# A change to a kernel

A Trainium2 kernel in Tile for eight cores. Each change is traced through the code before it is run; then its result is given, and at the end why.

## The kernel

This version passes the check below. Parts that the changes do not touch are left out, as marked.

~~~python
import ml_dtypes
import numpy as np
from concourse import mybir
BF = mybir.dt.bfloat16
F32 = mybir.dt.float32
F16 = mybir.dt.float16
I32 = mybir.dt.int32
ALU = mybir.AluOpType
ACT = mybir.ActivationFunctionType
AX = mybir.AxisListType
STEPS = (372, 186, 93)
# ... lines 12 to 18 stand in the diff
def _consts():
    p = np.arange(128)
    t8, bp = (p // 8) % 8, p % 8
    cols = {}
    cols["ident"] = np.eye(128)
    cols["i2"] = (p[:, None] % 64 == np.arange(64)[None]).astype(float)
    cols["m8t"] = (t8[:, None] == np.arange(8)[None]).astype(float)
    cols["m8"] = (bp[:, None] == np.arange(8)[None]).astype(float)
    h = p // 64
    c = np.arange(64)
    ct, cb, ch = c // 16, (c // 2) % 8, c % 2
    cols["spair"] = 0.5 * ((t8[:, None] // 2 == ct) & (bp[:, None] == cb) & (h[:, None] == ch))
    c = np.arange(128)
    ct, cb, ch = c // 16, (c // 2) % 8, c % 2
# ... lines 33 to 50 left out
def _body(tc, nc, ins, outs, cst, ps):
    V, S, G, T = nc.vector, nc.scalar, nc.gpsimd, nc.tensor
# ... lines 53 to 56 left out
    def K(name, rows=128):
        o, n = off[name]
        return ct[0:rows, o : o + n]
    NXT = 47
# ... lines 61 to 69 left out
        xv = x[:, 0:368, :].rearrange("b (k t) e -> b t k e", t=8)
# ... lines 71 to 91 left out
    G.dma_start(out=ct[:], in_=cd[:, :])
# ... lines 93 to 95 left out
    G.dma_start(out=wd[:], in_=ins["L0_tok_W_dbc"][:, 0:1, :].rearrange("l c e -> c l e"))
    G.dma_start(out=wt[:], in_=ins["L0_tok_W_dt"][:, :, :].rearrange("l e c -> c l e"))
    for h in range(2):
        G.dma_start(out=brow[64 * h : 64 * h + 1, :, :], in_=ins["L0_tok_b_dt"][:, :].unsqueeze(0))
# ... lines 100 to 105 left out
        for i, nm in enumerate(("L0_attn_Lambda_re", "L0_attn_Lambda_im")):
            nc.sync.dma_start(out=prm[64 * h : 64 * h + 64, i : i + 1], in_=ins[nm][:].unsqueeze(1))
        nc.sync.dma_start(out=prm[64 * h : 64 * h + 64, 2:3], in_=ins["L0_attn_log_step"][:, :])
    bt = cst.tile([64, 64, 2], BF, name="bt")
    cc = cst.tile([64, 64, 2], BF, name="cc")
    dd = cst.tile([64, 1], BF, name="dd")
    rw = cst.tile([32, 64], BF, name="rw")
    w1 = cst.tile([65, 512], BF, name="w1")
    w2 = cst.tile([128, 4, 64], BF, name="w2")
    b2w = cst.tile([32, 64], BF, name="b2w")
    rwt = cst.tile([65, 32], BF, name="rwt")
# ... lines 117 to 123 left out
    nc.sync.dma_start(out=w2[:], in_=ins["L0_ffn_W2"][:, :, :].flatten_outer_dims().rearrange("(c p) d -> p c d", p=128))
    nc.sync.dma_start(out=b2w[:], in_=ins["L0_ffn_b2"][:, :])
    ident = K("ident")
    i2 = K("i2")
    def psu():
        return ps.tile([128, 512], F32, name="u", bufs=2)
    def psm():
        return ps.tile([128, 512], F32, name="misc")
    sc = cst.tile([128, 16], F32, name="sc")
    ang = cst.tile([128, 2, 96], F32, name="ang")
# ... lines 134 to 147 stand in the diff
    G.tensor_copy(out=bdf[:], in_=bd[:])
    abf = mp.tile([128, 3, 64], BF, name="abf")
    HS = (slice(0, 64), slice(64, 128))
    S.activation(out=abf[:].rearrange("p l n -> p (l n)"), in_=al[:].rearrange("p l n -> p (l n)"), func=ACT.Exp)
    W = []
    def wu_piece(eng, wu, l, e0, e1):
        eng.tensor_tensor(
            out=wu[:, e0:e1, :],
            in0=abf[:, l, :].unsqueeze(1).to_broadcast([128, e1 - e0, 64]),
            in1=i2[:, e0:e1].unsqueeze(2).to_broadcast([128, e1 - e0, 64]),
            op=ALU.mult,
        )
# ... lines 160 to 183 stand in the diff
    add = sch.add
    E = mybir.EngineType
    groups = [((0, 256, "HA"), (256, 512, "HB")), ((0, 512, "H1"),), ((0, 512, "H2"),)]
    blk = [[dict() for _ in range(n)] for n in nblk]
    mt = [dict(), dict(), dict()]
    xav = [dict(), dict(), dict()]
    stepop = [dict(), dict(), dict()]
    brel = [dict(), dict(), dict()]
    aops = [dict(), dict(), dict()]
    ublk = [[dict() for _ in range((s + UB[l] - 1) // UB[l])] for l, s in enumerate(STEPS)]
    def xload(k0):
        ks = range(k0, min(k0 + 2, NXT))
        n = 64 * len(ks)
        st = {}
        def pe():
            st["p"] = psm()
            for i, k in enumerate(ks):
# ... lines 201 to 209 stand in the diff
    def ufront(l, kb):
        wu, w2b, wbc, dup = W[l]
        ub = UB[l]
# ... lines 213 to 219 stand in the diff
        if kb >= NU[l]:
            war = [stepop[l][ub * (kb - NU[l] + 1) - 2]]
        if kb >= 2:
            war.append(aops[l][kb - 2])
        xdep = [o for k in subs for o in xav[l][k]]
# ... lines 225 to 231 stand in the diff
            B["sp"] = wk.tile([128, 128], F32, name="sp", bufs=3)
            S.activation(out=B["sp"][:, 0:N], in_=B["p"][:, 0:N], func=ACT.Abs)
        def exp_():
            S.activation(out=B["sp"][:, 0:N], in_=B["sp"][:, 0:N], func=ACT.Exp, scale=-1.0)
        def ln_():
            S.activation(out=B["sp"][:, 0:N], in_=B["sp"][:, 0:N], func=ACT.Ln, bias=1.0)
        def dT_():
            B["dT"] = wk.tile([128, N], BF, name=f"dT{l}")
# ... lines 240 to 246 stand in the diff
                T.matmul(B["pu"][HS[1 - i], 0:N], lhsT=i2[hs, :], rhs=B["dT"][hs], start=True, stop=True)
        def dTs_():
            B["dTs"] = wk.tile([128, N], BF, name=f"dTs{l}")
            S.activation(out=B["dTs"][:], in_=B["pu"][:, 0:N], func=ACT.Copy)
        o1 = add("PM", N * 1.03, xdep + war, pe1, vt, acquire="misc", ni=8)
        oa = add("A", 51 + N * 0.834, [o1], abs_, vt)
        oe = add("A", 94 + N * 0.834, [oa], exp_, vt)
        ol = add("A", 94 + N * 0.834, [oe], ln_, vt)
        od = add("V", 68 + N * 1.04, [ol], dT_, vt - 20, release="misc")
        B["dxT_op"] = add("G", 135 + N * 2, [od], dxT_, vt - 20)
# ... lines 257 to 263 left out
        for g in range(ng):
# ... lines 265 to 272 left out
            def ex(g=g):
                S.activation(
                    out=B["a"][:, :, ne * g : ne * g + ne].rearrange("p c e -> p e c"),
                    in_=B[f"u{g}"][:].rearrange("p (e c) -> p e c", e=ne),
                    func=ACT.Exp,
                    scale=-1.0,
                )
            v = vt + sc_ * g / 2
            o = add("PS", 133, [ots] + wuop[l] + ([last] if last else []), lambda f=u1: f(0), v, acquire="u", ni=2 * ne)
            o = add("PS", 133, [o], lambda f=u1: f(ne // 2), v, ni=2 * ne)
            last = o
            ox_ = add("A", 478, [o], ex, v, release="u")
        aops[l][kb] = ox_
    def sfront(l, k):
# ... lines 287 to 293 stand in the diff
        ns = NS[l]
        war = [stepop[l][8 * (k - ns + 1) - 1], brel[l][k - ns]] if k >= ns else []
        c2 = B["c2"] = ct2[l][k % ns]
# ... lines 297 to 312 stand in the diff
                    out=c2[hs, :, :, h],
                    in_=B["p"][hs, 0:64].rearrange("p (t b) -> p t b", b=8),
                    func=ACT.Copy,
                    scale=0.5 if l < 2 else 1.0,
                )
        def cb_():
            junk = wk.tile([128, 64], BF, name="junk")
            B["cb"] = wk.tile([128, 1], F32, name=f"cb{l}")
            V.scalar_tensor_tensor(
                out=junk[:], in0=B["rw"][:, 0, :], scalar=1.0, in1=B["rw"][:, 1, :], op0=ALU.mult, op1=ALU.mult, accum_out=B["cb"][:]
            )
        def Bd_():
            B["Bd"] = wk.tile([128, 8, 64], BF, name=f"Bd{l}", bufs=ns)
            G.tensor_mul(
                out=B["Bd"][:],
                in0=B["rw"][:, 0:1, :].to_broadcast([128, 8, 64]),
                in1=K("m8t").unsqueeze(2).to_broadcast([128, 8, 64]),
            )
        def dxd_():
            B["dxd"] = wk.tile([128, 8, 64], BF, name=f"dxd{l}", bufs=ns)
            G.tensor_mul(
                out=B["dxd"][:],
                in0=B["rw"][:, 2:3, :].to_broadcast([128, 8, 64]),
                in1=K("m8").unsqueeze(2).to_broadcast([128, 8, 64]),
# ... lines 337 to 358 stand in the diff
        vt = sc_ * t + 60 * l
        B = blk[l][k]
        t1 = t + 1
        k1 = t1 // UB[l]
        if t1 >= STEPS[l]:
            return
        mb = MB[l]
        r1 = t1 % UB[l]
        ng = len(groups[l])
        outs_ = []
        for gi, (lo, hi, tag) in enumerate(groups[l]):
            key = (t, gi)
            n = hi - lo
            st = {}
            def outer(lo=lo, hi=hi, tag=tag, st=st):
                st["H"] = H = ps.tile([128, 512], F32, name=tag)
                for hs in HS:
                    T.matmul(
# ... lines 377 to 381 left out
                        skip_group_check=True,
# ... lines 383 to 386 left out
            def mul(lo=lo, hi=hi, st=st, gi=gi):
                if (t1 % 2 == 0 or t1 == 1) and gi == 0:
                    mt[l][t1 // 2] = wk.tile([128, 2, 512], BF, name=f"m{l}", bufs=mb)
# ... lines 390 to 410 left out
        stepop[l][t] = outs_[-1]
    def burst(l, k):
        lo8, hi = 8 * k, min(8 * k + 8, STEPS[l])
        sc_ = 2**l
        vt = sc_ * (hi + 2)
        B = blk[l][k]
        n = 64 if l < 2 else 128
        ops = B["ops"]
        def c():
            y = B["y"] = ps.tile([128, 512], F32, name="y")
            T.matmul(
# ... lines 422 to 427 stand in the diff
                for q in range(4):
                    T.matmul(
                        y[:, co + 4 * q : co + 4 * q + 4],
                        lhsT=mt[l][t // 2][:, t % 2, 128 * q : 128 * q + 128],
                        rhs=B["c2"][:, i, 2 * q : 2 * q + 2, :].rearrange("p a b -> p (a b)"),
                        start=False,
                        stop=t == hi - 1 and q == 3,
# ... lines 435 to 441 stand in the diff
            def ev():
                for h, hs in enumerate(HS):
                    src = B["y"][hs, 0:64].rearrange("p (t q a b) -> p t q a b", q=4, a=2, b=2)[:, 0:nt, :, h, :]
                    dst = xT[l + 1][hs, 32 * k : 32 * k + 8 * nt].rearrange("p (t q b) -> p t q b", q=4, b=2)
                    S.activation(out=dst, in_=src, func=ACT.Copy)
# ... lines 447 to 466 stand in the diff
        S.activation(out=dl, in_=prm[:, 2:3], func=ACT.Exp)
    def trig_r():
        V.tensor_copy(out=sc[:, 0:2], in_=prm[:, 0:2])
        V.tensor_mul(out=thn, in0=lim, in1=dl)
        V.tensor_scalar(out=ang[:, 1, :], in0=K("tt"), scalar1=thn, scalar2=1.0 / (2.0 * np.pi), op0=ALU.mult, op1=ALU.mult)
        V.tensor_scalar(out=ang[:, 0, :], in0=ang[:, 1, :], scalar1=0.25, scalar2=None, op0=ALU.add)
        V.tensor_copy(out=angi[:], in_=ang[:])
        V.tensor_tensor(out=ang[:], in0=ang[:], in1=angi[:], op=ALU.subtract)
    def trig_sin():
        S.activation(out=r_, in_=lre, func=ACT.Exp, scale=dl)
# ... lines 477 to 489 stand in the diff
                if (t + 1) % UB[l] == 0 and t + 1 < STEPS[l]:
# ... lines 491 to 500 stand in the diff
    LAT = {"PM": 250.0, "PS": 250.0, "PC": 250.0, "V": 140.0, "A": 190.0, "G": 190.0}
    SAME = {"PM": 0.0, "PS": 0.0, "PC": 0.0, "V": 70.0, "A": 140.0, "G": 70.0}
    PE = ("PM", "PS", "PC")
    def __init__(self):
        self.ops = []
        self.locks = {"misc": [0.0], "u": [0.0, 0.0], "y": [0.0]}
    def add(self, eng, dur, deps, emit, vt, acquire=None, release=None, ni=0, crit=False):
        o = _Op(eng, dur, deps, emit, vt, acquire, release, len(self.ops), ni)
        o.crit = crit
        self.ops.append(o)
        return o
    def run(self):
        free = {k: 0.0 for k in self.LAT}
        pe, mode, slots, block = 0.0, 0, 0, 0.0
# ... lines 515 to 523 left out
        while left:
# ... lines 525 to 548 left out
            fin = st + o.dur
# ... lines 550 to 565 left out
            if o.release:
                self.locks[o.release].append(fin + self.LAT[o.eng])
            for s in o.succ:
                s.n -= 1
                same = s.eng == o.eng or (s.eng in self.PE and o.eng in self.PE)
                s.ready = max(s.ready, fin + (self.SAME if same else self.LAT)[o.eng])
                if s.n == 0:
                    avail.append(s)
class _Op:
    def __init__(self, eng, dur, deps, emit, vt, acquire, release, idx, ni):
# ... lines 576 to 769 stand in the diff
~~~

## The check

Each version is built for the chip and then run in the instruction-level simulator with its race detector on. The run must end, and the outputs must be finite and agree with the reference within bounds. A version can fail by a data race, a semaphore race, a deadlock, NaN or inf, wrong values, a read of memory that it has not written, or a refusal by the build. The simulator fills memory that was never written with NaN and refuses most reads of bytes that still belong to an earlier tile. Tile gives a tile its slot at its first write; tiles of one tag take their slots in the order in which the code first writes them, while other ready work may be reordered; a deadlock over slots is found when the kernel is built. The race detector takes semaphore waits and drains, with what follows from them, as order. Queue order serves between TensorE's matmuls and transposes, except in the row-tile case below; on another engine it does not order a compute instruction's write after an earlier compute instruction's read, whatever the distance. It also counts as data races, when nothing orders them, two engines on one PSUM bank and 32-partition quadrant, reads included; two matmuls from different row tiles of one tiling mode into one bank and quadrant; and two Pool instructions in which different Q7 cores both read or both write the same 16 partitions, the cores being counted from each operand's start partition. A wait on an engine's compute instruction covers its earlier compute instructions. Most reads of SBUF or PSUM bytes last written under another tensor's name are refused, padding included.

## Change 1, to the kernel above

~~~diff
--- before.py
+++ after.py
@@ -12,7 +12,8 @@
 UB = (16, 8, 8)
 NU = (3, 2, 2)
 NS = (4, 2, 2)
-MB = (8, 6, 6)
+GATE = 60
+MB = (7, 5, 5)
 TWO_PI = 6.2831850
 def input_shard_spec():
     return {"x": (("core_a", "core_b", "hbm"), None, None)}
@@ -134,14 +135,14 @@
     angi = cst.tile([128, 2, 96], I32, name="angi")
     trig = cst.tile([128, 2, 96], F32, name="trig")
     cosT, sinT = trig[:, 0, :], trig[:, 1, :]
-    x3 = cst.tile([128, 12, 128], F32, name="x3")
+    ob = cst.tile([128, 12, 64], BF, name="ob")
     with tc.issue_after(pre0.ins):
         with tc.sbuf_pool(name="wk", bufs=2) as wk, tc.sbuf_pool(name="mp", bufs=1) as mp:
             _main(**{k: v for k, v in locals().items()})
         with tc.sbuf_pool(name="fp", bufs=1, reuse_waits="tile") as fp:
-            _final(tc, nc, ins, outs, fp, ps, V, S, G, T, K, ident, i2, psu, psm, sc, cosT, sinT, bt, cc, dd, rw, rwt, w1, w2, b2w, x3)
+            _gather(tc, nc, outs, fp, ob)
 def _main(tc, nc, ins, outs, mp, wk, ps, V, S, G, T, K, xr, al, wr, wd, wt, bd, brow, prm, ang, angi, bt, cc, dd, rw, w1, w2, b2w, rwt,
-          ident, i2, psu, psm, sc, trig, NXT, x3, **_):
+          ident, i2, psu, psm, sc, trig, NXT, ob, **_):
     lre, lim, dl, r_, thn = (sc[:, i : i + 1] for i in range(5))
     cosT, sinT = trig[:, 0, :], trig[:, 1, :]
     bdf = mp.tile([128, 3], F32, name="bdf")
@@ -160,24 +161,29 @@
     for l in range(3):
         wu = mp.tile([128, 64, 64], BF, name=f"wu{l}")
         wall = mp.tile([128, 192], BF, name=f"wall{l}")
-        dup = mp.tile([128, 64], BF, name=f"dup{l}")
+        dup = mp.tile([128, 128], BF, name=f"dup{l}")
         p = psm()
         for hs in HS:
             T.matmul(p[hs, 0:64], lhsT=wd[:, l, :], rhs=wt[:, l, :], start=True, stop=True)
         for hs in HS:
             T.matmul(p[hs, 64:192], lhsT=wr[:, l, :], rhs=ident, start=True, stop=True)
         V.tensor_copy(out=wall[:], in_=p[:, 0:192])
-        V.tensor_scalar(out=dup[:], in0=i2, scalar1=bdf[:, l : l + 1], scalar2=None, op0=ALU.mult)
+        V.tensor_scalar(
+            out=dup[:].rearrange("p (b e) -> p b e", b=2), in0=i2.unsqueeze(1).to_broadcast([128, 2, 64]),
+            scalar1=bdf[:, l : l + 1], scalar2=0.5 if l < 2 else 1.0, op0=ALU.mult, op1=ALU.mult,
+        )
         if l == 0:
             wu_piece(V, wu, 0, 0, 40)
             wu_piece(G, wu, 0, 40, 64)
         W.append((wu, wall[:, 0:64], wall[:, 64:192], dup))
-    xT = [mp.tile([128, n * 64], BF, name=f"xT{l}") for l, n in enumerate((48, 24, 12))]
-    for l, n in enumerate((376, 186, 93)):
+    xT = [None] + [mp.tile([128, n * 64], BF, name=f"xT{l}") for l, n in ((1, 24), (2, 12))]
+    x0t = {}
+    for l, n in ((1, 186), (2, 93)):
         V.memset(xT[l][:, 8 * n :], 0.0)
     ct2 = [[mp.tile([128, 8, 8, 2], BF, name=f"ct2{l}_{i}") for i in range(NS[l])] for l in range(3)]
+    xd = [[mp.tile([128, 8, 8, 2], BF, name=f"xd{l}_{i}") for i in range(NS[l])] for l in range(3)]
     for l in range(3):
-        for tl in ct2[l]:
+        for tl in ct2[l] + xd[l]:
             V.memset(tl[:], 0.0)
     nblk = [(s + 7) // 8 for s in STEPS]
     sch = Sched()
@@ -201,9 +207,13 @@
                 for hs in HS:
                     T.matmul(st["p"][hs, 64 * i : 64 * i + 64], lhsT=xr[hs, k, :], rhs=i2[hs, :], start=True, stop=True)
         def ev():
-            S.activation(out=xT[0][:, 64 * k0 : 64 * k0 + n], in_=st["p"][:, 0:n], func=ACT.Copy)
+            x0t[k0 // 2] = xt = wk.tile([128, 128], BF, name="xT0", bufs=4)
+            if n < 128:
+                V.memset(xt[:, n:], 0.0)
+            S.activation(out=xt[:, 0:n], in_=st["p"][:, 0:n], func=ACT.Copy)
         vt = 8 * k0 - 40
-        o = add("PM", 66, [], pe, vt, acquire="misc", ni=8)
+        war = [brel[0][k0 - 7]] if k0 >= 8 else []
+        o = add("PM", 66, war, pe, vt, acquire="misc", ni=8)
         o = add("A", 158, [o], ev, vt, release="misc")
         for k in ks:
             xav[0][k] = [o]
@@ -213,7 +223,7 @@
         N = 8 * ub
         sc_ = 2**l
         vt = sc_ * ub * kb - 14
-        xb = xT[l][:, N * kb : N * kb + N]
+        xv = lambda: x0t[kb][:] if l == 0 else xT[l][:, N * kb : N * kb + N]
         B = ublk[l][kb]
         subs = [k for k in range(kb * ub // 8, (kb + 1) * ub // 8) if k < nblk[l]]
         war = []
@@ -225,7 +235,7 @@
         def pe1():
             p = B["p"] = psm()
             for i, hs in enumerate(HS):
-                T.matmul(p[hs, 0:N], lhsT=w2b[hs], rhs=xb[hs], start=True, stop=False, skip_group_check=True)
+                T.matmul(p[hs, 0:N], lhsT=w2b[hs], rhs=xv()[hs], start=True, stop=False, skip_group_check=True)
             for hs in HS:
                 T.matmul(p[hs, 0:N], lhsT=brow[hs, l, :], rhs=K("ones")[hs, 0:N], start=False, stop=True, skip_group_check=True)
         def abs_():
@@ -240,7 +250,7 @@
             V.scalar_tensor_tensor(out=B["dT"][:], in0=B["p"][:, 0:N], scalar=0.0, in1=B["sp"][:, 0:N], op0=ALU.max, op1=ALU.add)
         def dxT_():
             B["dxT"] = wk.tile([128, N], BF, name=f"dxT{l}")
-            G.tensor_mul(out=B["dxT"][:], in0=B["dT"][:], in1=xb)
+            G.tensor_mul(out=B["dxT"][:], in0=B["dT"][:], in1=xv())
         def swap_():
             B["pu"] = psu()
             for i, hs in enumerate(HS):
@@ -287,7 +297,7 @@
         wu, w2b, wbc, dup = W[l]
         sc_ = 2**l
         vt = sc_ * 8 * k - 12
-        xb = xT[l][:, 64 * k : 64 * k + 64]
+        xv = lambda: x0t[k // 2][:, 64 * (k % 2) : 64 * (k % 2) + 64] if l == 0 else xT[l][:, 64 * k : 64 * k + 64]
         B = blk[l][k]
         kb, r = divmod(k, UB[l] // 8)
         U = ublk[l][kb]
@@ -297,16 +307,14 @@
         def pe2():
             p = B["p"] = psm()
             for hs in HS:
-                T.matmul(p[hs, 64:192], lhsT=xb[hs], rhs=wbc[hs, :], start=True, stop=True)
+                T.matmul(p[hs, 64:192], lhsT=xv()[hs], rhs=wbc[hs, :], start=True, stop=True)
             for hs in HS:
                 T.matmul(p[hs, 192:256], lhsT=U["dxT"][hs, 64 * r : 64 * r + 64], rhs=i2[hs, :], start=True, stop=True)
             for hs in HS:
-                T.matmul(p[hs, 256:320], lhsT=xb[hs], rhs=dup[hs], start=True, stop=True)
-            for hs in HS:
-                T.matmul(p[hs, 0:64], lhsT=wbc[hs, 64:128], rhs=xb[hs], start=True, stop=True)
+                T.matmul(p[hs, 0:64], lhsT=wbc[hs, 64:128], rhs=xv()[hs], start=True, stop=True)
         def rw_():
-            B["rw"] = wk.tile([128, 4, 64], BF, name=f"rw{l}", bufs=ns)
-            S.activation(out=B["rw"][:].rearrange("p a e -> p (a e)"), in_=B["p"][:, 64:320], func=ACT.Copy)
+            B["rw"] = wk.tile([128, 3, 64], BF, name=f"rw{l}", bufs=ns)
+            S.activation(out=B["rw"][:].rearrange("p a e -> p (a e)"), in_=B["p"][:, 64:256], func=ACT.Copy)
         def c2_():
             for h, hs in enumerate(HS):
                 S.activation(
@@ -337,22 +345,21 @@
             )
         def w_():
             B["w"] = wk.tile([128, 2, 64], BF, name=f"w{l}", bufs=ns)
-            V.scalar_tensor_tensor(
-                out=B["w"][:],
-                in0=B["rw"][:, 2:3, :].to_broadcast([128, 2, 64]),
-                scalar=B["cb"][:],
-                in1=B["rw"][:, 3:4, :].to_broadcast([128, 2, 64]),
-                op0=ALU.mult,
-                op1=ALU.add,
+            G.tensor_scalar(
+                out=B["w"][:], in0=B["rw"][:, 2:3, :].to_broadcast([128, 2, 64]), scalar1=B["cb"][:], scalar2=None, op0=ALU.mult
             )
-        o1 = add("PM", 170, xav[l][k] + war + [U["dxT_op"]], pe2, vt, acquire="misc", ni=16)
-        orw = add("A", 264, [o1], rw_, vt)
+        def xd_():
+            for h, hs in enumerate(HS):
+                G.tensor_copy(out=xd[l][k % ns][hs, :, :, h], in_=xv()[hs].rearrange("p (t b) -> p t b", b=8))
+        o1 = add("PM", 137, xav[l][k] + war + [U["dxT_op"]], pe2, vt, acquire="misc", ni=12)
+        orw = add("A", 211, [o1], rw_, vt)
         oc = add("A", 160, [o1, orw], c2_, vt, release="misc")
         oB = add("G", 995, [orw], Bd_, vt)
         oD = add("G", 995, [orw], dxd_, vt)
         ocb = add("V", 135, [orw], cb_, vt + 10)
-        ow = add("V", 196, [ocb], w_, vt + 10)
-        B["ops"] = dict(Bd=oB, dxd=oD, w=ow, c2=oc)
+        ow = add("G", 500, [ocb], w_, vt + 10)
+        ox = add("G", 352, xav[l][k] + war, xd_, vt + 10)
+        B["ops"] = dict(Bd=oB, dxd=oD, w=ow, c2=oc, xd=ox)
     def steps(l, t):
         k, i = divmod(t, 8)
         sc_ = 2**l
@@ -422,6 +429,10 @@
                 y[:, 0:n], lhsT=B["w"][:].rearrange("p a e -> p (a e)"), rhs=K("spair" if l < 2 else "sfull"),
                 start=True, stop=False, skip_group_check=True,
             )
+            xz, dup = xd[l][k % NS[l]], W[l][3]
+            for s in range(2 if l < 2 else 1):
+                rhs = xz[:, s::2, :, :] if l < 2 else xz[:]
+                T.matmul(y[:, 0:n].rearrange("p (t b h) -> p t b h", b=8, h=2), lhsT=dup[:], rhs=rhs, start=False, stop=False, skip_group_check=True)
             for t in range(max(lo8, 1), hi):
                 i = t % 8
                 co = 16 * (i // 2 if l < 2 else i)
@@ -435,7 +446,7 @@
                         skip_group_check=True,
                     )
         ts = [t for t in range(max(lo8, 1), hi)]
-        o = add("PC", 40 + 108 * len(ts), [ops["w"], ops["c2"]] + [stepop[l][t - 1] for t in ts[-1:]], c, vt, acquire="y", ni=2 + 8 * len(ts))
+        o = add("PC", 110 + 108 * len(ts), [ops["w"], ops["c2"], ops["xd"]] + [stepop[l][t - 1] for t in ts[-1:]], c, vt, acquire="y", ni=6 + 8 * len(ts))
         nt = hi - lo8
         if l < 2:
             nt //= 2
@@ -447,20 +458,13 @@
             o = add("A", 156, [o], ev, vt, release="y")
             xav[l + 1].setdefault(k // 2, []).append(o)
         else:
-            parts = []
-            for h in range(2):
-                t0 = lo8
-                while t0 < hi:
-                    tg = t0 // 12
-                    t1 = min(hi, 12 * tg + 12)
-                    parts.append((h, t0, t1, tg))
-                    t0 = t1
             def ev():
-                for h, t0, t1, tg in parts:
-                    src = B["y"][HS[h], 0:128].rearrange("p (t q a b) -> p t q a b", q=4, a=2, b=2)[:, t0 - lo8 : t1 - lo8, :, h, :]
-                    dst = x3[HS[h], t0 - 12 * tg : t1 - 12 * tg, :].rearrange("p j (g b q a) -> p j q a b g", b=2, q=4, a=2)[:, :, :, h, :, tg]
+                for h in range(2):
+                    src = B["y"][HS[h], 0:128].rearrange("p (t q a b) -> p t q a b", q=4, a=2, b=2)[:, 0:nt, :, h, :]
+                    dst = x3[HS[h], k % 4, 0:nt, :].rearrange("p t (b q a) -> p t q a b", b=2, q=4)[:, :, :, h, :]
                     S.activation(out=dst, in_=src, func=ACT.Copy)
-            o = add("A", 84 * len(parts), [o], ev, vt, release="y")
+            o = add("A", 210, [o] + ([rop[k - 4]] if k >= 4 else []), ev, vt, release="y")
+            chunk(k, o)
         brel[l][k] = o
     lre, lim, dl, r_, thn = (sc[:, i : i + 1] for i in range(5))
     def trig_dl():
@@ -477,13 +481,286 @@
         S.activation(out=trig[:], in_=ang[:], func=ACT.Sin, scale=TWO_PI)
         S.preload_act_table_set("natural_log_exp_and_others")
     wuop = [[], [], []]
-    for k0 in range(0, NXT, 2):
-        xload(k0)
+    F = {}
+    rop = {}
+    scans, fins = {}, {}
+    carry = {}
+    def ft(name, shape, dt=F32, bufs=1):
+        return wk.tile(shape, dt, name=name, bufs=bufs)
+    x3 = mp.tile([128, 4, 8, 16], F32, name="x3")
+    xnT2 = [mp.tile([65, 128], BF, name=f"xnT{i}") for i in range(2)]
+    rm = mp.tile([128, 16, 8], F32, name="rm")
+    i2f = mp.tile([128, 64], F32, name="i2f")
+    bw = mp.tile([64, 2, 128], BF, name="bw")
+    cw = mp.tile([128, 2, 64], BF, name="cw")
+    dg = mp.tile([64, 64], BF, name="dg")
+    df = mp.tile([64, 1], F32, name="df")
+    bb = mp.tile([64, 4, 64], BF, name="bb")
+    ccat = mp.tile([64, 2, 2, 64], BF, name="ccat")
+    for i in range(2):
+        V.memset(xnT2[i][64:65, :], 1.0)
+    G.memset(x3[:], 0.0)
+    V.tensor_copy(out=i2f[:], in_=i2)
+    eps = sc[:, 12:13]
+    V.memset(eps, 1e-5)
+    def s5_weights(dep):
+        lre, lim, dl, r_, thn = (sc[:, i : i + 1] for i in range(5))
+        nre, nim, inv, fre, fim, t0, t1 = (sc[0:64, i : i + 1] for i in range(5, 12))
+        lr, li, rr = lre[0:64], lim[0:64], r_[0:64]
+        c1, s1 = cosT[0:64, 1:2], sinT[0:64, 1:2]
+        br, bi = bt[:, :, 0], bt[:, :, 1]
+        st = {}
+        def g1():
+            G.tensor_mul(out=nre, in0=rr, in1=c1)
+            G.tensor_scalar(out=nre, in0=nre, scalar1=-1.0, scalar2=None, op0=ALU.add)
+            G.tensor_mul(out=nim, in0=rr, in1=s1)
+            G.tensor_mul(out=t0, in0=lr, in1=lr)
+            G.tensor_mul(out=t1, in0=li, in1=li)
+            G.tensor_add(out=t0, in0=t0, in1=t1)
+        def v1():
+            V.reciprocal(out=inv, in_=t0)
+        def g2():
+            G.tensor_mul(out=fre, in0=nre, in1=lr)
+            G.tensor_mul(out=t0, in0=nim, in1=li)
+            G.tensor_add(out=fre, in0=fre, in1=t0)
+            G.tensor_mul(out=fre, in0=fre, in1=inv)
+            G.tensor_mul(out=fim, in0=nim, in1=lr)
+            G.tensor_mul(out=t0, in0=nre, in1=li)
+            G.tensor_sub(out=fim, in0=fim, in1=t0)
+            G.tensor_mul(out=fim, in0=fim, in1=inv)
+        def g3():
+            b0 = ft("ta", [128, 128], bufs=2)
+            b1 = ft("tb", [128, 128], bufs=2)
+            bf = [b0[0:64, 0:64], b0[0:64, 64:128], b1[0:64, 0:64], b1[0:64, 64:128]]
+            G.tensor_scalar(out=bf[0], in0=br, scalar1=fre, scalar2=None, op0=ALU.mult)
+            G.tensor_scalar(out=bf[1], in0=bi, scalar1=fim, scalar2=None, op0=ALU.mult)
+            G.tensor_scalar(out=bf[2], in0=bi, scalar1=fre, scalar2=None, op0=ALU.mult)
+            G.tensor_scalar(out=bf[3], in0=br, scalar1=fim, scalar2=None, op0=ALU.mult)
+            G.tensor_sub(out=bb[:, 0, :], in0=bf[0], in1=bf[1])
+            G.tensor_add(out=bb[:, 1, :], in0=bf[2], in1=bf[3])
+            G.tensor_copy(out=bb[:, 2, :], in_=bb[:, 1, :])
+            G.tensor_sub(out=bb[:, 3, :], in0=bf[1], in1=bf[0])
+        def g4():
+            for i, (j, f) in enumerate(((0, 2.0), (1, -2.0), (1, -2.0), (0, -2.0))):
+                G.tensor_scalar(out=ccat[:, i // 2, i % 2, :], in0=cc[:, :, j], scalar1=f, scalar2=None, op0=ALU.mult)
+            G.tensor_copy(out=df[:], in_=dd[:])
+            G.tensor_scalar(out=dg[:], in0=ident[0:64, 0:64], scalar1=df[:], scalar2=None, op0=ALU.mult)
+        def g5():
+            G.tensor_scalar(out=rm[:].rearrange("p b t -> p (b t)"), in0=ident[:, 0:1].to_broadcast([128, 128]), scalar1=0.0, scalar2=r_, op0=ALU.mult, op1=ALU.add)
+            G.memset(rm[:, :, 0:1], 0.0)
+        def pe():
+            p = st["p"] = yb()
+            for i in range(4):
+                T.matmul(p[0:64, 64 * i : 64 * i + 64], lhsT=bb[:, i, :], rhs=ident[0:64, 0:64], start=True, stop=True)
+        def pe2():
+            p = st["p"]
+            for i in range(2):
+                T.matmul(p[:, 256 + 64 * i : 320 + 64 * i], lhsT=ccat[:, i, :, :].rearrange("p a b -> p (a b)"), rhs=ident[0:64, 0:64], start=True, stop=True)
+            T.matmul(p[0:64, 384:416], lhsT=rw[:], rhs=ident[0:32, 0:32], start=True, stop=True)
+        def cp():
+            p = st["p"]
+            S.activation(out=bw[:].rearrange("p a b -> p (a b)"), in_=p[0:64, 0:256], func=ACT.Copy)
+            S.activation(out=cw[:].rearrange("p a b -> p (a b)"), in_=p[:, 256:384], func=ACT.Copy)
+            S.activation(out=rwt[0:64, :], in_=p[0:64, 384:416], func=ACT.Copy)
+        o = add("G", 900, [dep], g1, 50)
+        o = add("V", 90, [o], v1, 50)
+        o = add("G", 1200, [o], g2, 52)
+        o = add("G", 2200, [o], g3, 52)
+        o = add("G", 2000, [o], g4, 52)
+        o5 = add("G", 500, [o], g5, 52)
+        o = add("PC", 250, [o], pe, 52, acquire="y", ni=8)
+        o = add("PC", 250, [o], pe2, 52, ni=6)
+        o = add("A", 600, [o], cp, 52, release="y")
+        return [o, o5]
+    def yb():
+        return ps.tile([128, 512], F32, name="y")
+    def chunk(k, evop):
+        C = {}
+        vt = 4*8*k+200
+        c2b = 2
+        LK = ("y","u")[k % len(("y","u"))]
+        bank = (yb, psm, psu)[k % 3]
+        def ln(src, dst_name):
+            def bn():
+                C["st"] = ft("lnst", [128, 6], bufs=2)
+                C["mv"] = ft("lnmv", [128, 2], bufs=2)
+                V.bn_stats(out=C["st"][:], in_=C[src][:])
+                V.bn_aggr(out=C["mv"][:], in_=C["st"][:])
+            def lnl():
+                C["rs"] = ft("lnrs", [128, 1], bufs=2)
+                S.activation(out=C["rs"][:], in_=C["mv"][:, 1:2], func=ACT.Ln, bias=eps)
+            def lne():
+                S.activation(out=C["rs"][:], in_=C["rs"][:], func=ACT.Exp, scale=-0.5)
+            def ap():
+                C[dst_name] = ft(dst_name, [128, 64], BF, c2b)
+                V.tensor_scalar(out=C[dst_name][:], in0=C[src][:], scalar1=C["mv"][:, 0:1], scalar2=C["rs"][:], op0=ALU.subtract, op1=ALU.mult)
+            return bn, lnl, lne, ap
+        def seq(o, ops):
+            for eng, dur, fn, kw in ops:
+                o = add(eng, dur, o if isinstance(o, list) else [o], fn, vt, **kw)
+            return o
+        def R():
+            C["p"] = bank()
+            T.matmul(C["p"][:, 0:64], lhsT=x3[:, k % 4, :, :].rearrange("p t b -> p (t b)"), rhs=i2f[:], start=True, stop=True)
+        def Rc():
+            C["R"] = ft("Rk", [128, 64], bufs=c2b)
+            S.activation(out=C["R"][:], in_=C["p"][:, 0:64], func=ACT.Copy)
+        o = rop[k] = add("PC", 400, [evop, stepop[0][GATE]] + ([fins[k - 2]] if k >= 2 else []), R, vt, acquire=LK, ni=2)
+        o = add("A", 104, [o], Rc, vt, release=LK)
+        l1, l2, l3, l4 = ln("R", "un")
+        def tr():
+            C["p"] = bank()
+            T.matmul(C["p"][0:64, 0:128], lhsT=C["un"][:], rhs=ident, start=True, stop=True)
+        def trc():
+            C["uT"] = ft("uT", [64, 128], BF, c2b)
+            S.activation(out=C["uT"][:], in_=C["p"][0:64, 0:128], func=ACT.Copy)
+        def Bu():
+            C["p"] = bank()
+            for i in range(2):
+                T.matmul(C["p"][:, 128 * i : 128 * i + 128], lhsT=bw[:, i, :], rhs=C["uT"][:], start=True, stop=True)
+        def tab(tb_):
+            return tb_[:, 8 * k : 8 * k + 8]
+        def rot():
+            C["ta"] = ft("ta", [128, 128], bufs=2)
+            C["tb"] = ft("tb", [128, 128], bufs=2)
+            for i, (nm, tb_) in enumerate((("ta", cosT), ("tb", sinT))):
+                V.tensor_tensor(
+                    out=C[nm][:].rearrange("p (b t) -> p t b", t=8),
+                    in0=C["p"][:, 128 * i : 128 * i + 128].rearrange("p (t b) -> p t b", b=16),
+                    in1=tab(tb_).unsqueeze(2).to_broadcast([128, 8, 16]),
+                    op=ALU.mult,
+                )
+        def zadd():
+            C["zin"] = ft("zin", [128, 16, 8])
+            V.tensor_tensor(out=C["zin"][:].rearrange("p b t -> p (b t)"), in0=C["ta"][:], in1=C["tb"][:], op=ALU.add)
+            if k:
+                V.scalar_tensor_tensor(
+                    out=C["zin"][:, :, 0], in0=carry["z"][:, :, 7], scalar=sc[:, 3:4], in1=C["zin"][:, :, 0], op0=ALU.mult, op1=ALU.add
+                )
+        def scan():
+            C["z"] = carry["z"] = ft("z", [128, 16, 8], bufs=2)
+            fl = lambda t_: t_[:].rearrange("p b t -> p (b t)")
+            V.tensor_tensor_scan(out=fl(C["z"]), data0=fl(rm), data1=fl(C["zin"]), initial=0.0, op0=ALU.mult, op1=ALU.add)
+        def wab(nm, tb_, eng):
+            def f():
+                C[nm] = ft(nm, [128, 128], BF, c2b)
+                eng.tensor_tensor(
+                    out=C[nm][:].rearrange("p (t b) -> p b t", b=16),
+                    in0=C["z"][:],
+                    in1=tab(tb_).unsqueeze(1).to_broadcast([128, 16, 8]),
+                    op=ALU.mult,
+                )
+            return f
+        def X4p():
+            C["p"] = bank()
+            o_ = C["p"][:, 0:64]
+            T.matmul(o_, lhsT=C["uT"][:], rhs=dg[:], start=True, stop=False)
+            T.matmul(o_, lhsT=C["wa"][:], rhs=cw[:, 0, :], start=False, stop=False)
+            T.matmul(o_, lhsT=C["wb"][:], rhs=cw[:, 1, :], start=False, stop=True)
+        def X4():
+            C["X4"] = ft("X4", [128, 64], bufs=c2b)
+            V.tensor_tensor(out=C["X4"][:], in0=C["p"][:, 0:64], in1=C["R"][:], op=ALU.add)
+        o = seq(
+            o,
+            [
+                ("V", 220, l1, {}),
+                ("A", 95, l2, {}),
+                ("A", 95, l3, {}),
+                ("V", 160, l4, {}),
+                ("PC", 66, tr, dict(acquire=LK, ni=2)),
+                ("A", 158, trc, dict(release=LK)),
+            ],
+        )
+        o = seq(
+            [o] + F["w"],
+            [
+                ("PC", 132, Bu, dict(acquire=LK, ni=4)),
+                ("V", 400, rot, dict(release=LK)),
+            ],
+        )
+        o = seq([o] + ([scans[k - 1]] if k else []), [("V", 280, zadd, {}), ("V", 330, scan, {})])
+        scans[k] = o
+        oa = add("V", 200, [o], wab("wa", cosT, V), vt)
+        ob_ = add("G", 400, [o], wab("wb", sinT, G), vt)
+        o = add("PC", 100, [oa, ob_], X4p, vt, acquire=LK, ni=6)
+        o = add("V", 133, [o], X4, vt, release=LK)
+        m1, m2, m3, m4 = ln("X4", "xn")
+        def tr2():
+            C["p"] = bank()
+            T.matmul(C["p"][0:64, 0:128], lhsT=C["xn"][:], rhs=ident, start=True, stop=True)
+        def tr2c():
+            S.activation(out=xnT2[k % 2][0:64, :], in_=C["p"][0:64, 0:128], func=ACT.Copy)
+        def lgp():
+            C["p"] = bank()
+            T.matmul(C["p"][:, 0:32], lhsT=xnT2[k % 2][:], rhs=rwt[:], start=True, stop=True)
+        def route():
+            lg = C["p"][:, 0:32]
+            C["mx"] = ft("mx", [128, 2], bufs=2)
+            eq = ft("eq", [128, 32], BF, 2)
+            V.tensor_reduce(out=C["mx"][:, 0:1], in_=lg, axis=AX.X, op=ALU.max)
+            V.scalar_tensor_tensor(out=eq[:], in0=lg, scalar=C["mx"][:, 0:1], in1=K("nio"), op0=ALU.is_equal, op1=ALU.mult)
+            C["eq"] = eq
+        def route2():
+            V.tensor_reduce(out=C["mx"][:, 1:2], in_=C["eq"][:], axis=AX.X, op=ALU.max)
+            C["noh"] = ft("noh", [128, 32], BF, c2b)
+            V.tensor_scalar(out=C["noh"][:], in0=K("nio"), scalar1=C["mx"][:, 1:2], scalar2=None, op0=ALU.not_equal)
+        def tr3():
+            C["p"] = bank()
+            T.matmul(C["p"][0:32, 0:128], lhsT=C["noh"][:], rhs=ident, start=True, stop=True)
+        def tr3c():
+            C["nohT"] = ft("nohT", [32, 128], BF, c2b)
+            C["ohT"] = ft("ohT", [32, 128], BF, c2b)
+            S.activation(out=C["nohT"][:], in_=C["p"][0:32, 0:128], func=ACT.Copy)
+            S.activation(out=C["ohT"][:], in_=C["p"][0:32, 0:128], func=ACT.Identity, scale=-1.0, bias=1.0)
+        def hp():
+            C["p"] = bank()
+            for q in range(4):
+                o_ = C["p"][:, 128 * q : 128 * q + 128]
+                T.matmul(o_, lhsT=w1[:, 128 * q : 128 * q + 128], rhs=xnT2[k % 2][:], start=True, stop=False)
+                T.matmul(o_, lhsT=K("ec", 32)[:, 128 * q : 128 * q + 128], rhs=C["nohT"][:], start=False, stop=True)
+        def relu():
+            C["h"] = ft("hT", [128, 512], BF, c2b)
+            S.activation(out=C["h"][:], in_=C["p"][:], func=ACT.Relu)
+        def outp():
+            C["p"] = bank()
+            o_ = C["p"][:, 0:64]
+            T.matmul(o_, lhsT=C["ohT"][:], rhs=b2w[:], start=True, stop=False)
+            for q in range(4):
+                T.matmul(o_, lhsT=C["h"][:, 128 * q : 128 * q + 128], rhs=w2[:, q, :], start=False, stop=q == 3)
+        def fin():
+            V.scalar_tensor_tensor(out=ob[:, k, :], in0=C["p"][:, 0:64], scalar=0.0, in1=C["X4"][:], op0=ALU.max, op1=ALU.add)
+        fins[k] = seq(
+            o,
+            [
+                ("V", 220, m1, {}),
+                ("A", 95, m2, {}),
+                ("A", 95, m3, {}),
+                ("V", 160, m4, {}),
+                ("PC", 66, tr2, dict(acquire=LK, ni=2)),
+                ("A", 158, tr2c, dict(release=LK)),
+                ("PC", 30, lgp, dict(acquire=LK, ni=2)),
+                ("V", 200, route, dict(release=LK)),
+                ("V", 170, route2, {}),
+                ("PC", 66, tr3, dict(acquire=LK, ni=2)),
+                ("A", 320, tr3c, dict(release=LK)),
+                ("PC", 530, hp, dict(acquire=LK, ni=16)),
+                ("A", 478, relu, dict(release=LK)),
+                ("PC", 170, outp, dict(acquire=LK, ni=10)),
+                ("V", 135, fin, dict(release=LK)),
+            ],
+        )
     for l in range(3):
+        if l == 1:
+            o = add("A", 150, [stepop[0][40]], trig_dl, 40)
+            o = add("V", 1000, [o], trig_r, 40)
+            F["w"] = s5_weights(add("A", 3000, [o], trig_sin, 40))
         if l:
             for e0 in range(0, 64, 16):
                 fn = lambda l=l, e0=e0: wu_piece(G, W[l][0], l, e0, e0 + 16)
                 wuop[l].append(add("G", 1800, [stepop[0][12 * l - 12]], fn, 20 * l - 20))
+        if l == 0:
+            for k0 in (0, 2, 4, 6):
+                xload(k0)
         ufront(l, 0)
         for k in range(nblk[l]):
             for t in range(8 * k, min(8 * k + 8, STEPS[l])):
@@ -491,10 +768,8 @@
                     ufront(l, (t + 1) // UB[l])
                 steps(l, t)
             burst(l, k)
-    o = add("A", 150, [stepop[0][40]], trig_dl, 40)
-    o = add("V", 1000, [o], trig_r, 40)
-    add("A", 3000, [o], trig_sin, 40)
-    add("G", 1308, [stepop[0][14]], lambda: G.memset(x3[:], 0.0), 6)
+            if l == 0 and k % 2 and k + 7 < NXT:
+                xload(k + 7)
     with tc.manual_schedule(engines={E.PE, E.DVE, E.Activation, E.Pool}):
         sch.run()
 class Sched:
@@ -576,194 +851,19 @@
         self.eng, self.dur, self.deps, self.emit, self.vt = eng, dur, deps, emit, vt
         self.acquire, self.release, self.idx, self.ni = acquire, release, idx, ni
         self.succ, self.ready, self.n = [], 0.0, 0
-def _final(tc, nc, ins, outs, fp, ps, V, S, G, T, K, ident, i2, psu, psm, sc, cosT, sinT, bt, cc, dd, rw, rwt, w1, w2, b2w, x3):
-    lre, lim, dl, r_, thn = (sc[:, i : i + 1] for i in range(5))
-    nre, nim, inv, fre, fim, t0, t1 = (sc[0:64, i : i + 1] for i in range(5, 12))
-    eps = sc[:, 12:13]
-    V.memset(eps, 1e-5)
-    lr, li, rr = lre[0:64], lim[0:64], r_[0:64]
-    c1, s1 = cosT[0:64, 1:2], sinT[0:64, 1:2]
-    G.tensor_mul(out=nre, in0=rr, in1=c1)
-    G.tensor_scalar(out=nre, in0=nre, scalar1=-1.0, scalar2=None, op0=ALU.add)
-    G.tensor_mul(out=nim, in0=rr, in1=s1)
-    G.tensor_mul(out=t0, in0=lr, in1=lr)
-    G.tensor_mul(out=t1, in0=li, in1=li)
-    G.tensor_add(out=t0, in0=t0, in1=t1)
-    V.reciprocal(out=inv, in_=t0)
-    G.tensor_mul(out=fre, in0=nre, in1=lr)
-    G.tensor_mul(out=t0, in0=nim, in1=li)
-    G.tensor_add(out=fre, in0=fre, in1=t0)
-    G.tensor_mul(out=fre, in0=fre, in1=inv)
-    G.tensor_mul(out=fim, in0=nim, in1=lr)
-    G.tensor_mul(out=t0, in0=nre, in1=li)
-    G.tensor_sub(out=fim, in0=fim, in1=t0)
-    G.tensor_mul(out=fim, in0=fim, in1=inv)
-    bb = fp.tile([64, 4, 64], BF, name="bb")
-    bf = fp.tile([64, 4, 64], F32, name="bf")
-    br, bi = bt[:, :, 0], bt[:, :, 1]
-    G.tensor_scalar(out=bf[:, 0, :], in0=br, scalar1=fre, scalar2=None, op0=ALU.mult)
-    G.tensor_scalar(out=bf[:, 1, :], in0=bi, scalar1=fim, scalar2=None, op0=ALU.mult)
-    G.tensor_scalar(out=bf[:, 2, :], in0=bi, scalar1=fre, scalar2=None, op0=ALU.mult)
-    G.tensor_scalar(out=bf[:, 3, :], in0=br, scalar1=fim, scalar2=None, op0=ALU.mult)
-    G.tensor_sub(out=bb[:, 0, :], in0=bf[:, 0, :], in1=bf[:, 1, :])
-    G.tensor_add(out=bb[:, 1, :], in0=bf[:, 2, :], in1=bf[:, 3, :])
-    G.tensor_copy(out=bb[:, 2, :], in_=bb[:, 1, :])
-    G.tensor_sub(out=bb[:, 3, :], in0=bf[:, 1, :], in1=bf[:, 0, :])
-    p = psm()
-    for i in range(4):
-        T.matmul(p[0:64, 64 * i : 64 * i + 64], lhsT=bb[:, i, :], rhs=ident[0:64, 0:64], start=True, stop=True)
-    bw = fp.tile([64, 2, 128], BF, name="bw")
-    S.activation(out=bw[:].rearrange("p a b -> p (a b)"), in_=p[0:64, 0:256], func=ACT.Copy)
-    ccat = fp.tile([64, 2, 2, 64], BF, name="ccat")
-    for i, (j, f) in enumerate(((0, 2.0), (1, -2.0), (1, -2.0), (0, -2.0))):
-        G.tensor_scalar(out=ccat[:, i // 2, i % 2, :], in0=cc[:, :, j], scalar1=f, scalar2=None, op0=ALU.mult)
-    p = psm()
-    for i in range(2):
-        T.matmul(p[:, 64 * i : 64 * i + 64], lhsT=ccat[:, i, :, :].rearrange("p a b -> p (a b)"), rhs=ident[0:64, 0:64], start=True, stop=True)
-    T.matmul(p[0:64, 128:160], lhsT=rw[:], rhs=ident[0:32, 0:32], start=True, stop=True)
-    cw = fp.tile([128, 2, 64], BF, name="cw")
-    S.activation(out=cw[:].rearrange("p a b -> p (a b)"), in_=p[:, 0:128], func=ACT.Copy)
-    S.activation(out=rwt[0:64, :], in_=p[0:64, 128:160], func=ACT.Copy)
-    dg = fp.tile([64, 64], BF, name="dg")
-    df = fp.tile([64, 1], F32, name="df")
-    G.tensor_copy(out=df[:], in_=dd[:])
-    G.tensor_scalar(out=dg[:], in0=ident[0:64, 0:64], scalar1=df[:], scalar2=None, op0=ALU.mult)
-    rm = fp.tile([128, 16, 96], F32, name="rm")
-    G.tensor_scalar(out=rm[:].rearrange("p b t -> p (b t)"), in0=K("ident")[:, 0:1].to_broadcast([128, 1536]), scalar1=0.0, scalar2=r_, op0=ALU.mult, op1=ALU.add)
-    G.memset(rm[:, :, 0:1], 0.0)
-    i2f = fp.tile([128, 64], F32, name="i2f")
-    G.tensor_copy(out=i2f[:], in_=i2)
-    R = fp.tile([128, 12, 64], F32, name="R")
-    for j0, j1 in ((0, 8), (8, 12)):
-        p = psu()
-        for j in range(j0, j1):
-            T.matmul(p[:, 64 * (j - j0) : 64 * (j - j0) + 64], lhsT=x3[:, j, :], rhs=i2f[:], start=True, stop=True)
-        V.tensor_copy(out=R[:, j0:j1, :], in_=p[:, 0 : 64 * (j1 - j0)].rearrange("p (j e) -> p j e", e=64))
-    def layernorm(src, dst):
-        s = fp.tile([128, 12], F32, name="lns")
-        V.tensor_reduce(out=s[:], in_=src, axis=AX.X, op=ALU.add)
-        V.tensor_scalar(out=s[:], in0=s[:], scalar1=1.0 / 64, scalar2=None, op0=ALU.mult)
-        xc = fp.tile([128, 12, 64], F32, name="lnxc", bufs=1)
-        V.tensor_tensor(out=xc[:], in0=src, in1=s[:].unsqueeze(2).to_broadcast([128, 12, 64]), op=ALU.subtract)
-        sq = fp.tile([128, 12, 64], F32, name="lnsq", bufs=1)
-        S.activation(out=sq[:], in_=xc[:], func=ACT.Square)
-        v = fp.tile([128, 12], F32, name="lnv")
-        V.tensor_reduce(out=v[:], in_=sq[:], axis=AX.X, op=ALU.add)
-        S.activation(out=v[:], in_=v[:], func=ACT.Ln, scale=1.0 / 64, bias=eps)
-        S.activation(out=v[:], in_=v[:], func=ACT.Exp, scale=-0.5)
-        V.tensor_tensor(out=dst, in0=xc[:], in1=v[:].unsqueeze(2).to_broadcast([128, 12, 64]), op=ALU.mult)
-    def transpose_rows(src, dst):
-        for c in range(3):
-            p = psu()
-            for j in range(4):
-                T.matmul(p[0:64, 128 * j : 128 * j + 128], lhsT=src[:, 4 * c + j, :], rhs=ident, start=True, stop=True)
-            S.activation(out=dst[0:64, 4 * c : 4 * c + 4, :].rearrange("p a b -> p (a b)"), in_=p[0:64, :], func=ACT.Copy)
-    un = fp.tile([128, 12, 64], BF, name="un")
-    layernorm(R[:], un[:])
-    uT = fp.tile([64, 12, 128], BF, name="uT")
-    transpose_rows(un, uT)
-    zin = fp.tile([128, 16, 8, 12], F32, name="zin")
-    for c in range(3):
-        pa = ps.tile([128, 512], F32, name="HA")
-        pb = ps.tile([128, 512], F32, name="HB")
-        rhs = uT[:, 4 * c : 4 * c + 4, :].rearrange("p a b -> p (a b)")
-        T.matmul(pa[:], lhsT=bw[:, 0, :], rhs=rhs, start=True, stop=True)
-        T.matmul(pb[:], lhsT=bw[:, 1, :], rhs=rhs, start=True, stop=True)
-        ta = fp.tile([128, 4, 8, 16], F32, name="ta", bufs=1)
-        tb = fp.tile([128, 4, 8, 16], F32, name="tb", bufs=1)
-        def tv(tab):
-            return tab.rearrange("p (g j) -> p j g", j=12)[:, 4 * c : 4 * c + 4, :].unsqueeze(3).to_broadcast([128, 4, 8, 16])
-        V.tensor_tensor(out=ta[:], in0=pa[:].rearrange("p (j g b) -> p j g b", j=4, b=16), in1=tv(cosT), op=ALU.mult)
-        V.tensor_tensor(out=tb[:], in0=pb[:].rearrange("p (j g b) -> p j g b", j=4, b=16), in1=tv(sinT), op=ALU.mult)
-        G.tensor_add(
-            out=zin[:, :, :, 4 * c : 4 * c + 4].rearrange("p b g j -> p j g b"),
-            in0=ta[:],
-            in1=tb[:],
-        )
-    z = fp.tile([128, 16, 96], F32, name="z")
-    V.tensor_tensor_scan(
-        out=z[:].rearrange("p b t -> p (b t)"), data0=rm[:].rearrange("p b t -> p (b t)"),
-        data1=zin[:].rearrange("p b g j -> p (b g j)"), initial=0.0, op0=ALU.mult, op1=ALU.add,
-    )
-    wa = fp.tile([128, 12, 128], BF, name="wa")
-    wb = fp.tile([128, 12, 128], BF, name="wb")
-    for wt_, tab, eng in ((wa, cosT, V), (wb, sinT, G)):
-        eng.tensor_tensor(
-            out=wt_[:].rearrange("p j (g b) -> p b g j", b=16),
-            in0=z[:].rearrange("p b (g j) -> p b g j", j=12),
-            in1=tab.rearrange("p (g j) -> p g j", j=12).unsqueeze(1).to_broadcast([128, 16, 8, 12]),
-            op=ALU.mult,
-        )
-    X4 = fp.tile([128, 12, 64], F32, name="X4")
-    for j0, j1 in ((0, 8), (8, 12)):
-        p = psu()
-        for j in range(j0, j1):
-            o = p[:, 64 * (j - j0) : 64 * (j - j0) + 64]
-            T.matmul(o, lhsT=uT[:, j, :], rhs=dg[:], start=True, stop=False)
-            T.matmul(o, lhsT=wa[:, j, :], rhs=cw[:, 0, :], start=False, stop=False)
-            T.matmul(o, lhsT=wb[:, j, :], rhs=cw[:, 1, :], start=False, stop=True)
-        V.tensor_tensor(out=X4[:, j0:j1, :], in0=p[:, 0 : 64 * (j1 - j0)].rearrange("p (j e) -> p j e", e=64), in1=R[:, j0:j1, :], op=ALU.add)
-    xn = fp.tile([128, 12, 64], BF, name="xn")
-    layernorm(X4[:], xn[:])
-    xnT = fp.tile([65, 12, 128], BF, name="xnT")
-    G.memset(xnT[64:65, :, :], 1.0)
-    transpose_rows(xn, xnT)
-    lg = psm()
-    for j in range(12):
-        T.matmul(lg[:, 32 * j : 32 * j + 32], lhsT=xnT[:, j, :], rhs=rwt[:], start=True, stop=True)
-    lgv = lg[:, 0:384].rearrange("p (j k) -> p j k", k=32)
-    mx = fp.tile([128, 12], F32, name="mx")
-    V.tensor_reduce(out=mx[:], in_=lgv, axis=AX.X, op=ALU.max)
-    eq = fp.tile([128, 12, 32], BF, name="eq")
-    V.tensor_tensor(out=eq[:], in0=lgv, in1=mx[:].unsqueeze(2).to_broadcast([128, 12, 32]), op=ALU.is_equal)
-    nio = K("nio").unsqueeze(1).to_broadcast([128, 12, 32])
-    V.tensor_tensor(out=eq[:], in0=eq[:], in1=nio, op=ALU.mult)
-    mi = fp.tile([128, 12], F32, name="mi")
-    V.tensor_reduce(out=mi[:], in_=eq[:], axis=AX.X, op=ALU.max)
-    noh = fp.tile([128, 12, 32], BF, name="noh")
-    V.tensor_tensor(out=noh[:], in0=nio, in1=mi[:].unsqueeze(2).to_broadcast([128, 12, 32]), op=ALU.not_equal)
-    nohT = fp.tile([32, 12, 128], BF, name="nohT")
-    ohT = fp.tile([32, 12, 128], BF, name="ohT")
-    for c in range(3):
-        p = psu()
-        for j in range(4):
-            T.matmul(p[0:32, 128 * j : 128 * j + 128], lhsT=noh[:, 4 * c + j, :], rhs=ident, start=True, stop=True)
-        f = lambda tl: tl[:, 4 * c : 4 * c + 4, :].rearrange("p a b -> p (a b)")
-        S.activation(out=f(nohT), in_=p[0:32, :], func=ACT.Copy)
-        V.tensor_scalar(out=f(ohT), in0=p[0:32, :], scalar1=-1.0, scalar2=1.0, op0=ALU.mult, op1=ALU.add)
-    hT = fp.tile([128, 4, 1536], BF, name="hT")
-    ob = fp.tile([128, 12, 64], BF, name="ob")
-    tags = ("HA", "HB", "H1", "H2")
-    for c in range(3):
-        for q in range(4):
-            p = ps.tile([128, 512], F32, name=tags[q])
-            T.matmul(p[:], lhsT=w1[:, 128 * q : 128 * q + 128], rhs=xnT[:, 4 * c : 4 * c + 4, :].rearrange("p a b -> p (a b)"), start=True, stop=False)
-            T.matmul(p[:], lhsT=K("ec", 32)[:, 128 * q : 128 * q + 128], rhs=nohT[:, 4 * c : 4 * c + 4, :].rearrange("p a b -> p (a b)"), start=False, stop=True)
-            d = hT[:, q, 512 * c : 512 * c + 512]
-            if q % 2:
-                V.tensor_scalar(out=d, in0=p[:], scalar1=0.0, scalar2=None, op0=ALU.max)
-            else:
-                S.activation(out=d, in_=p[:], func=ACT.Relu)
-        p = psu()
-        for j in range(4):
-            o = p[:, 64 * j : 64 * j + 64]
-            jj = 4 * c + j
-            T.matmul(o, lhsT=ohT[:, jj, :], rhs=b2w[:], start=True, stop=False)
-            for q in range(4):
-                T.matmul(o, lhsT=hT[:, q, 128 * jj : 128 * jj + 128], rhs=w2[:, q, :], start=False, stop=q == 3)
-        V.scalar_tensor_tensor(
-            out=ob[:, 4 * c : 4 * c + 4, :], in0=p[:, 0:256].rearrange("p (j e) -> p j e", e=64), scalar=0.0,
-            in1=X4[:, 4 * c : 4 * c + 4, :], op0=ALU.max, op1=ALU.add,
-        )
-    every = fp.tile([128, 8, 768], BF, name="every")
-    obf = ob[:].rearrange("p j e -> p (j e)")
-    with tc.collective(replica_groups=[list(range(8))], shared_outs=[every[:]], sems=1) as ccx:
-        (recv,) = ccx.sems
-        inc = ccx.remote_dma_broadcast_einops(every[:], obf, remote_sem=recv, repeat="R p f -> S p R f")
-        ccx.wait_inc(recv, 16, acquire=[every[:]])
+def _gather(tc, nc, outs, fp, ob):
     out = outs[0]
+    ea = fp.tile([128, 8, 704], BF, name="ea")
+    eb = fp.tile([128, 8, 64], BF, name="eb")
+    with tc.collective(replica_groups=[list(range(8))], shared_outs=[ea[:], eb[:]], sems=2) as ccx:
+        ra, rb = ccx.sems
+        ccx.remote_dma_broadcast_einops(ea[:], ob[:, 0:11, :].rearrange("p k e -> p (k e)"), remote_sem=ra, repeat="R p f -> S p R f")
+        ccx.remote_dma_broadcast_einops(eb[:], ob[:, 11, :], remote_sem=rb, repeat="R p f -> S p R f")
+        ccx.wait_inc(ra, 16, acquire=[ea[:]])
+        ccx.wait_inc(rb, 16, acquire=[eb[:]])
     for r in range(8):
         eng = nc.sync if r % 2 else nc.scalar
-        dst = out[16 * r : 16 * r + 16, :, :].rearrange("b t e -> b (t e)")
-        eng.dma_start(out=dst[:, 0 : 84 * 64].rearrange("b (g f) -> g b f", f=768), in_=every[0:112, r, :])
-        eng.dma_start(out=dst[:, 84 * 64 : 93 * 64], in_=every[112:128, r, 0:576])
+        dst = out[16 * r : 16 * r + 16, 0:88, :].rearrange("b (k t) e -> t b k e", t=8)
+        for t in range(8):
+            eng.dma_start(out=dst[t], in_=ea[16 * t : 16 * t + 16, r, :].rearrange("p (k e) -> p k e", e=64))
+        eng.dma_start(out=out[16 * r : 16 * r + 16, 88:93, :].rearrange("b t e -> t b e"), in_=eb[0:80, r, :])
~~~

### Trace

1. Hunks in order.
- Constants: `GATE = 60`, `MB` drops to (7, 5, 5).
- `x3` leaves `cst`, `ob` enters; `_final` becomes `_gather`.
- `dup{l}` widens to 128 columns and takes the scale.
- `xT0` becomes a four-slot `wk` tag; `xd` tiles are added, zeroed by V.
- `xload` gains a wait on `brel[0][k0 - 7]`; readers go through `xv()`.
- `pe2` loses columns 256:320, `rw` has 3 rows, `w_` moves to G, `xd_` is new on G.
- `burst` adds matmuls of `dup` with `xd`; layer 2 evacuates into a ring `x3[:, k % 4]` and calls `chunk(k, o)`.
- `s5_weights` and `chunk` run inside the scheduled region on PSUM tags `y`, `misc`, `u`.
- `xload` calls are interleaved with the bursts.
- The gather is split into `ea` and `eb`, with two semaphores.

2. `xT0` ring. `xload(k0)` makes tile k0/2. First trips are k0 = 0, 2, 4, 6, filling four slots. k0 = 8 comes after `burst(0, 1)` and waits on `brel[0][1]`, the last block that tile 0 serves. The last is k = 39, k0 = 46, tile 23, with n = 64 and `V.memset(xt[:, n:], 0.0)` for the rest. `ufront(0, 23)` reads 128 columns, all written. Block 1's `brel` follows its burst, which has `ops["xd"]` and `ops["w"]` as dependencies, and the block's `pe2` follows `dxT_op`. So all readers of tile 0 are emitted before its reuse. Dictionary lookups: `ufront(0, kb)` runs at t = 16kb - 1, and `xload(2kb)` was called after block 2kb - 7. That closes.

3. `dup` and `xd` in the burst. For l < 2, n = 64, the output view is [128, 4, 8, 2] and `xz[:, s::2, :, :]` is [128, 4, 8, 2]. `dup[:]` gives 128 output partitions, as the opening `w` matmul does with `start=True`. The flags that follow are `start=False`, so they add to bits just set. The column index t, b, h has h least, and `xd_` fills only `[hs, :, :, h]`; the other half stays at the zero from `V.memset`. The shift of the `dup` term from `w` to this product is consistent, with 0.5 for the pair average.

4. `w_` on G reads SBUF only: `B["rw"]` with two broadcast copies and a [128, 1] fp32 scalar. Legal for Pool. `rw` has three rows, and nothing printed reads row 3 any more.

5. `xd_` on G with h = 1 starts at partition 64 in both operands. Counted from the operand's start, core 0 takes partitions 64 to 79, while `dxT_`, a whole-height G operation, has core 4 reading those of the same x tile. Is anything ordering the two reads? `xd_` depends on `xav[l][k] + war`, not on `dxT_op`, and a read after a read of SBUF gives no data dependency. This stays an open possible race in simulation, met only if the build ends.

6. Layer 2 evacuation. For k ≥ 4 `ev` waits on `rop[k - 4]`, the read of the same `x3` slot. Source and destination are both p, t, q, b in shape. k = 11 has nt = 5, so the last 24 positions minus 19 written are not the measure; the count is simply t = 5, 6, 7 left from chunk 7.
Correction of the wording: three of eight time rows are old but written data, and they feed only rows 80 to 127 plus later scan positions, of which `eb[0:80]` exports none. Closed.

7. Locks and banks in `chunk`. The lines are `LK = ("y","u")[k % len(("y","u"))]` and `bank = (yb, psm, psu)[k % 3]`. By hand:
- k = 0: lock y, bank y.
- k = 1: lock u, bank misc.
- k = 2: lock y, bank u.
- k = 3: lock u, bank y.
- k = 4: lock y, bank misc.
- k = 5: lock u, bank u.
Only k = 0, 5, 6, 11 hold the lock of the bank they write. The locks are `{"misc": [0.0], "u": [0.0, 0.0], "y": [0.0]}`, so `misc` and `y` are modelled with one tile each. `psm()` names no `bufs` and the lock list implies one slot.

8. Does a wrong lock merely cost time, since Tile adds the slot wait? Take k = 1. `ufront` takes misc for tile A in `pe1`; then come `abs_`, `exp_`, `ln_` on ACT and `dT_` on V, which reads `B["p"]` and releases. The model sees u free and may emit chunk 1's `tr` on PE during that chain, creating misc tile B. Its matmul must wait until A's last reader, `dT_`, has run. PE is in code order under `tc.manual_schedule`, so every PE instruction emitted after B waits too.

9. Which ACT and V instructions are emitted between B and `dT_`? The model believes B is written at once. Chunk 1's `trc` on ACT becomes ready about 250 ns after a 66 ns matmul, while A's chain of three ACT operations and a V operation takes several times that. Once `trc` is emitted ahead of `ln_`, ACT waits at `trc` for B, B waits for A's release, and A's release waits for `dT_`, which needs `ln_` behind `trc`. That is a cycle. A second form needs no chunk reader: a step's `outer` on PE after B feeds `mul`, and with that `mul` on V before `dT_` the same cycle closes.

10. Do the two overlap? Chunk 1 starts after layer 2's block 1 and `stepop[0][GATE]`, so it runs while layers 0 to 2 are still stepping. misc is taken by every `sfront`, `ufront` and `xload` of all layers, and chunk 1 draws seven misc banks after `R`. Chunks 3, 4, 7, 9 and 10 repeat it on y or misc: at k = 3, `yb()` under lock u meets `burst` tiles whose `ev` is on ACT. The selection loop is in left-out lines, so the exact instant cannot be named; but nothing printed keeps these apart, over some fifty wrongly locked banks.

11. Remaining places. `s5_weights` takes y with `yb()`, matching. It writes `rwt[0:64]` and `sc` columns 5 to 11 before `F["w"]` consumers. `_gather`: t rows land at `16 * t`, `ea` has 704 = 11 × 64 columns, each semaphore has its own wait.

12. Weighing. The ring and the new product hold. The lock and bank tables disagree for eight of twelve chunks, and the slot wait in a fixed engine order then forms a cycle that the build finds before any simulation. The possible Pool race of step 5 would come only later. The forecast is a deadlock over PSUM slots.

Verdict before the run: it deadlocks (chance of passing: 14 in 100).

### Result

The version deadlocked.

~~~text
concourse.bass_interp.DeadlockException: Deadlock detected!
Tile y_12104 (needed by I-12105, InstMatmult from kernel.py::428) is waiting for a slot of tag 'y' (without tag= or offset=, a tile's tag is its name) of pool 'ps' (bufs=1); all of that tag's slots are held by y_12057.
If the tiles on a line above must be live at the same time, raise bufs= for their tag or give some of them another tag.
Core 0, ins I-12106, InstMatmult from kernel.py::435 deadlocked waiting for instruction I-12105, InstMatmult from kernel.py::428 to start in instruction I-12106
Core 0, ins I-12107, InstMatmult from kernel.py::435 deadlocked waiting for instruction I-12106, InstMatmult from kernel.py::435 to start in instruction I-12107
Core 0, ins I-12107, InstMatmult from kernel.py::435 deadlocked waiting for instruction I-12105, InstMatmult from kernel.py::428 to start in instruction I-12107
Core 0, ins I-12108, InstMatmult from kernel.py::440 deadlocked waiting for instruction I-12107, InstMatmult from kernel.py::435 to start in instruction I-12108
Core 0, ins I-12108, InstMatmult from kernel.py::440 deadlocked waiting for instruction I-12105, InstMatmult from kernel.py::428 to start in instruction I-12108
Core 0, ins I-12109, InstMatmult from kernel.py::440 deadlocked waiting for instruction I-12108, InstMatmult from kernel.py::440 to start in instruction I-12109
Core 0, ins I-12109, InstMatmult from kernel.py::440 deadlocked waiting for instruction I-12107, InstMatmult from kernel.py::435 to start in instruction I-12109
Core 0, ins I-12109, InstMatmult from kernel.py::440 deadlocked waiting for instruction I-12105, InstMatmult from kernel.py::428 to start in instruction I-12109
Core 0, ins I-12110, InstMatmult from kernel.py::440 deadlocked waiting for instruction I-12109, InstMatmult from kernel.py::440 to start in instruction I-12110
Core 0, ins I-12110, InstMatmult from kernel.py::440 deadlocked waiting for instruction I-12108, Inst
~~~

## Trying a fix

Steps 7 to 9 found it. y_12104 is the burst's tile, first written at line 428; y_12057 likely belongs to chunk 3 or 9, which calls yb() under lock u. LK must name its bank's tag. For step 5's possible Pool race, `xd_` moves to V.

~~~diff
--- before.py
+++ after.py
@@ -351,5 +351,5 @@
         def xd_():
             for h, hs in enumerate(HS):
-                G.tensor_copy(out=xd[l][k % ns][hs, :, :, h], in_=xv()[hs].rearrange("p (t b) -> p t b", b=8))
+                V.tensor_copy(out=xd[l][k % ns][hs, :, :, h], in_=xv()[hs].rearrange("p (t b) -> p t b", b=8))
         o1 = add("PM", 137, xav[l][k] + war + [U["dxT_op"]], pe2, vt, acquire="misc", ni=12)
         orw = add("A", 211, [o1], rw_, vt)
@@ -359,5 +359,5 @@
         ocb = add("V", 135, [orw], cb_, vt + 10)
         ow = add("G", 500, [ocb], w_, vt + 10)
-        ox = add("G", 352, xav[l][k] + war, xd_, vt + 10)
+        ox = add("V", 260, xav[l][k] + war, xd_, vt + 10)
         B["ops"] = dict(Bd=oB, dxd=oD, w=ow, c2=oc, xd=ox)
     def steps(l, t):
@@ -579,5 +579,5 @@
         vt = 4*8*k+200
         c2b = 2
-        LK = ("y","u")[k % len(("y","u"))]
+        LK = ("y", "misc", "u")[k % 3]
         bank = (yb, psm, psu)[k % 3]
         def ln(src, dst_name):
~~~

With LK cycling over y, misc and u as bank does, every chunk tile is written only after the model has emitted the last reader of the slot, so no slot wait points forward in engine order. On V the half-height copies meet no Q7 core question. PSUM stays at its tags' slots. Open risks are the left-out slot waits behind the smaller MB, and values in the new chunk path that no run has reached. Chance of passing: 68 in 100.

The patched version passed the check.

The run confirms that the patched version passes the check; it was not run on a chip. The `LK` line cures the fault: each chunk allocation now holds its own tag's lock. The chunks keep their three banks and stay inside the scheduled region. Both parts of the patch ran together, so that the `LK` line alone is the cure rests on the code, not on a separate run. Step 5 left the Pool race open and no run reported one, so moving `xd_` to V, which gives up its Pool placement, is not proven needed.

## Why change 1 failed

The rule that decides the case comes from the code and the message: where nothing else orders the slot's last reader before the next tile, the modelled lock must be that of the tag allocated, with no more tokens than slots. The emission order is fixed from that model, and Tile adds the slot wait afterwards.

Before the change no chunk ran inside the scheduled region. `_final` drew its PSUM tiles after `sch.run()` had ended, so its allocations could not fall between a burst's tile and its reader.

On a chip. The build stops while the instructions are being ordered, so no program exists and nothing reaches a chip.

The trace in hindsight. The forecast of a deadlock over PSUM slots was right. Step 7 decided it by tabulating lock against bank, and step 10 named the kind of collision reported: `yb()` under lock u against burst tiles. Steps 8 and 9 worked the cycle on `misc`; the message shows `y`. The printed message is cut off and does not name the code behind `y_12057`; of the printed users of tag `y`, only chunks 3 and 9 draw it without holding the `y` lock.

Step 10 is false twice. "seven misc banks after `R`": `tr`, `Bu`, `X4p`, `tr2`, `lgp`, `tr3`, `hp`, `outp` make eight. "some fifty wrongly locked banks": nine per chunk over eight chunks is 72.

The emission instants in steps 8 to 10 rested on left-out selection lines and estimated times. On step 5's Pool doubt: the failing version stopped in the build, and the patched version no longer has those copies on Pool.

To carry over. When code under a hand-written scheduler picks a PSUM tag and its lock by separate index expressions, tabulate both over all trips and check that each allocation holds the lock of its own tag, with no more tokens than slots, or that other dependencies put the slot's last reader earlier in the emission order.
